# A change to a kernel

A Trainium2 kernel in Tile for eight cores. Each change is traced through the code before it is run; then its result is given, and at the end why.

## The inputs

From the reference program:

~~~python
kernel_name = 'mk_rec_standalone_d1_rec_r8_39ea29'
_drawn_inputs = setup_float32
def setup_float32(seed: int=0):
    np.random.seed(seed)
    _w = jnp.asarray
    def _rec_inputs():
        import jax
        import jax.numpy as jnp
        _rk = jax.random.key(0)
        r_features = jax.random.uniform(jax.random.fold_in(_rk, 1), (512, 2, 5128), jnp.float32, 0.0, 1)
        r_stm = 0.00782532 + 1.00527 * jax.random.normal(jax.random.fold_in(_rk, 2), (512, 2, 1), jnp.float32)
        return (r_features, r_stm)
    r_features, r_stm = _rec_inputs()
    def _L0_rec_setup():
        import jax, jax.numpy as jnp
        import numpy as np
        B, P, NUM_FEATURES, M = (512, 2, 5128, 512)
        key = jax.random.key(0)
        ks = jax.random.split(key, 8)
        return {'features': jax.random.uniform(ks[0], (B, P, NUM_FEATURES), dtype=jnp.float32), 'stm': jax.random.normal(ks[1], (B, P, 1), dtype=jnp.float32), 'W_ft': jax.random.normal(ks[2], (M, NUM_FEATURES), dtype=jnp.float32) * 0.01, 'b_ft': jax.random.normal(ks[3], (M,), dtype=jnp.float32) * 0.01, 'W1': jax.random.normal(ks[4], (32, 2 * M), dtype=jnp.float32) * 0.05, 'b1': jax.random.normal(ks[5], (32,), dtype=jnp.float32) * 0.05, 'W2': jax.random.normal(ks[6], (1, 32), dtype=jnp.float32) * 0.1, 'b2': jax.random.normal(ks[7], (1,), dtype=jnp.float32) * 0.1}
    _L0_rec_all = _L0_rec_setup()
    _L0_rec_in = {k: v for k, v in _L0_rec_all.items() if k in ('W_ft', 'b_ft', 'W1', 'b1', 'W2', 'b2')}
    del _L0_rec_all
    return {'r_features': r_features, 'r_stm': r_stm, 'L0_rec_W_ft': _L0_rec_in['W_ft'], 'L0_rec_b_ft': _L0_rec_in['b_ft'], 'L0_rec_W1': _L0_rec_in['W1'], 'L0_rec_b1': _L0_rec_in['b1'], 'L0_rec_W2': _L0_rec_in['W2'], 'L0_rec_b2': _L0_rec_in['b2']}
def setup_float32(seed=0):
    import zlib
    import numpy as np
    out = dict(_drawn_inputs(seed))
    spreads = {}
    factors = {'L0_rec_b_ft': 2.8}
    for name, (base, spread) in spreads.items():
        noise = np.random.default_rng([zlib.crc32(name.encode()), seed]).standard_normal(out[name].shape)
        drawn = base * np.exp(spread * noise) if base else spread * noise
        out[name] = jnp.asarray(drawn.astype(out[name].dtype))
    for name, factor in factors.items():
        out[name] = (out[name] * factor).astype(out[name].dtype)
    return out
def setup_inputs():
    return {k: jnp.asarray(v).astype(jnp.bfloat16) for k, v in setup_float32(0).items()}
~~~

## The kernel

This version passes the check below.

~~~python
from concourse import bass, mybir
from concourse.libnrt import (
    PhysicalAddress,
    get_dma_mask_from_physical,
    logical_to_physical_core_id,
)
from concourse.masks import make_identity
CHIP = 8
NODE = 128
AX = ("core_a", "core_b", "hbm")
KT = 5
FS = 641
PAIRS = [("A", 6), ("B", 4), ("C", 2)]
STEP = {2 * _j + _s: (_n, _q, _s) for _j, (_n, _q) in enumerate(PAIRS) for _s in range(2)}
STEP |= {6 + _h: ("s", 1, _h) for _h in range(2)}
QW, QO = 256, 96
LEAD = (0, 0, 0, QO)
def input_shard_spec():
    return {
        "L0_rec_W_ft": (None, AX),
        "r_stm": (AX, None, None),
    }
def _mask(src, dst, n):
    free = get_dma_mask_from_physical(src, dst)
    eng = [e for e in range(16) if free >> e & 1][:n]
    return sum(1 << e for e in eng), len(eng)
def kernel(tc, ins, outs):
    nc = tc.nc
    bf = mybir.dt.bfloat16
    f32 = mybir.dt.float32
    A = mybir.AluOpType
    ET = mybir.EngineType
    F = mybir.ActivationFunctionType
    X, W = ins["r_features"], ins["L0_rec_W_ft"]
    Xr = X[:, :, :].rearrange("b p f -> (b p) f")
    out = outs[0]
    with (
        tc.sbuf_pool(name="s", bufs=1) as pool,
        tc.psum_pool(name="ring", bufs=4) as ring,
        tc.psum_pool(name="pone", bufs=1) as pone,
    ):
        wn = [pool.tile([128, FS], bf, name=f"wn{mb}") for mb in range(4)]
        xn = pool.tile([128, 640], bf, name="xn")
        xa = pool.tile([128, 4, QO + QW], bf, name="xa")
        xp = {n: pool.tile([128, j, QO + QW], bf, name=f"xp{n}") for n, j in (("B0", 4), ("B1", 4), ("C", 8))}
        xb = pool.tile([128, 4, QO + QW], bf, name="xb")
        xo = pool.tile([128, 640], bf, name="xo")
        wt = pool.tile([128, KT, 512], bf, name="wt")
        xt = [pool.tile([128, KT, 128], bf, name=f"xt{i}") for i in range(8)]
        part = [pool.tile([128, 512], bf, name=f"part{s}") for s in range(6)]
        part += [pool.tile([128, 256], bf, name=f"part6{h}") for h in range(2)]
        recv = {f"{n}{j}": pool.tile([128, 512], bf, name=f"recv{n}{j}") for n, _ in PAIRS for j in range(2)}
        recv |= {f"s{h}": pool.tile([128, 256], bf, name=f"recvs{h}") for h in range(2)}
        sums = {n: pool.tile([128, 512], bf, name=f"sum{n}") for n in ("A", "B", "AB", "AC", "all")}
        ident = pool.tile([128, 128], bf, name="ident")
        diag = pool.tile([128, 128], bf, name="diag")
        junk = pool.tile([128, 512], bf, name="junk")
        xlt = pool.tile([9, 128], bf, name="xlt")
        stm_b = pool.tile([9, 128], bf, name="stm_b")
        xl9 = pool.tile([128, 128], bf, name="xl9")
        wl9 = pool.tile([128, 512], bf, name="wl9")
        wlr = pool.tile([1, 512], bf, name="wlr")
        stm_c = pool.tile([128, 1], bf, name="stm_c")
        stm_f = pool.tile([128, 1], f32, name="stm_f")
        w1n = pool.tile([128, 8, 32], bf, name="w1n")
        w1t = pool.tile([128, 8, 32], bf, name="w1t")
        b1r = pool.tile([1, 32], bf, name="b1r")
        b2r = pool.tile([64, 1], bf, name="b2r")
        w1s = pool.tile([128, 8, 32], bf, name="w1s")
        w2c = pool.tile([128, 32], bf, name="w2c")
        drop = pool.tile([64, 32], f32, name="drop")
        drops = pool.tile([64, 1], f32, name="drops")
        top = pool.tile([64, 33], f32, name="top")
        rise = [pool.tile([1, 33], bf, name=f"rise{j}") for j in range(2)]
        ones = pool.tile([1, 64], bf, name="ones")
        warm = pool.tile([1, 64], bf, name="warm")
        l1 = [pool.tile([128, 128], bf, name=f"l1{h}") for h in range(4)]
        l2w = pool.tile([64, 33], f32, name="l2w")
        res = pool.tile([64, 1], bf, name="res")
        gat = nc.dram_tensor("gat", [8, 64], bf)
        bank = [pone.tile([128, 512], f32, name=f"bank{h}") for h in range(4)]
        red = [t[:, 0:128] for t in bank]
        with tc.manual_schedule(engines={ET.PE, ET.DVE, ET.Activation, ET.SP, ET.Pool}):
            make_identity(nc, ident[:])
            nc.vector.memset(junk[:], 0.0)
            nc.vector.memset(ones[:], 1.0)
            nc.vector.memset(wl9[:], 0.0)
            def xor(p, s):
                return (p | s) - (p & s)
            def quarters(dst, row, n, qs=range(4), eng=nc.sync, p=None):
                for i in qs:
                    eng.dma_start(
                        out=dst[32 * i : 32 * i + 32, :, QO - LEAD[i] : QO - LEAD[i] + QW],
                        in_=Xr[bass.ds(row(p), n), bass.ds(p * FS + 160 * i - LEAD[i], QW)].rearrange(
                            "(j b) c -> b j c", b=32
                        ),
                    )
            def row(i):
                _, q, s = STEP[i]
                return (lambda p: xor(p, 1) * 128) if i == 6 else (lambda p: (6 - (p & 6) if q == 6 else xor(p & 6, q)) * 128 + 128 * s)
            pidp = nc.gpsimd.partition_id()
            quarters(xa, row(1), 128, [3], nc.gpsimd, pidp)
            quarters(xp["B0"], row(2), 128, range(2, 4), nc.gpsimd, pidp)
            quarters(xp["B1"], row(3), 128, range(2, 4), nc.gpsimd, pidp)
            quarters(xp["C"], row(4), 256, range(2, 4), nc.gpsimd, pidp)
            stm = ins["r_stm"][:, :, :].rearrange("b p o -> (b p o)")
            with tc.collective(
                replica_groups=[list(range(8))],
                shared_outs=[r[:] for r in recv.values()] + [gat[:], wl9[0:8, :]],
                sems=6,
            ) as cc:
                nc.vector.memset(xlt[:], 1.0)
                def load_w(mb, eng):
                    eng.dma_start(out=wn[mb][:], in_=W[128 * mb : 128 * mb + 128, :])
                load_w(0, nc.sync)
                load_w(1, nc.scalar)
                load_w(2, nc.scalar)
                nc.scalar.dma_start(out=stm_c[:], in_=stm.unsqueeze(1))
                pid = nc.sync.partition_id()
                f0 = pid * FS
                nc.sync.dma_start(out=xn[:], in_=Xr[bass.ds(row(0)(pid), 128), bass.ds(f0, 640)])
                nc.vector.memset(xl9[:], 0.0)
                nc.scalar.copy(warm[:], ones[:])
                nc.vector.memset(wn[3][:, 0:512], 0.0)
                load_w(3, nc.scalar)
                quarters(xa, row(1), 128, range(3), p=pid)
                quarters(xp["B0"], row(2), 128, range(2), p=pid)
                quarters(xp["B1"], row(3), 128, range(2), p=pid)
                quarters(xp["C"], row(4), 256, range(2), p=pid)
                quarters(xb, row(6), 128, p=pid)
                nc.sync.dma_start(out=xo[:], in_=Xr[bass.ds(pid * 128, 128), bass.ds(f0, 640)])
                nc.sync.dma_start(out=stm_b[:], in_=stm.unsqueeze(0).to_broadcast([9, 128]))
                nc.sync.dma_start(
                    out=xlt[0:8, :], in_=Xr[bass.ds(pid * 128, 128), 640 : 8 * FS : FS].rearrange("n r -> r n")
                )
                w1v = ins["L0_rec_W1"][:, :].rearrange("n (c i a) -> i n c a", i=4, a=32)
                nc.gpsimd.dma_start(out=wlr[:], in_=W[:, 640:641].rearrange("m o -> o m"))
                nc.gpsimd.dma_start(out=wl9[8:9, :], in_=ins["L0_rec_b_ft"][:].unsqueeze(0))
                for i in range(4):
                    nc.sync.dma_start(out=w1n[32 * i : 32 * i + 32], in_=w1v[i])
                for h in range(2):
                    nc.sync.dma_start(
                        out=w2c[64 * h : 64 * h + 64], in_=ins["L0_rec_W2"][:, :].to_broadcast([64, 32])
                    )
                nc.sync.dma_start(out=b1r[:], in_=ins["L0_rec_b1"][:].unsqueeze(0))
                nc.sync.dma_start(out=b2r[:], in_=ins["L0_rec_b2"][:].unsqueeze(0).to_broadcast([64, 1]))
                idle = ring.tile([128, 512], f32, name="acc")
                for w in (512, 512, 512, 512, 128):
                    nc.tensor.matmul(idle[:, 0:w], lhsT=junk[:, 0:128], rhs=junk[:, 0:w], start=True, stop=True)
                def transposes(src, dst, spec):
                    v = src[:, 0:640].rearrange("p (c k) -> p k c", k=KT)
                    for t, ks, copy in spec:
                        t = t[:].bitcast(bf)[:, 0 : 128 * len(ks)].rearrange("p (k c) -> p k c", c=128)
                        for k in ks:
                            nc.tensor.transpose(t[:, k - ks[0], :], v[:, k], ident[:])
                        copy(dst[:, ks[0] : ks[-1] + 1, :], t)
                def wcols(mb):
                    return wt[:, :, 128 * mb : 128 * mb + 128]
                def dve_xpose(dst, src):
                    v = src[:, :, QO : QO + 160].rearrange("p j (a k) -> p k j a", k=KT)
                    for k in range(KT):
                        nc.vector.transpose(dst[:, k, :], v[:, k])
                def acc():
                    return ring.tile([128, 512], f32, name="acc")
                def mm(a, i, lo=0, hi=512):
                    for k in range(KT):
                        nc.tensor.matmul(a, lhsT=xt[i][:, k, :], rhs=wt[:, k, lo:hi], start=k == 0, stop=k == KT - 1)
                def into_red(src, lo, dg, mb, last=False):
                    nc.tensor.matmul(
                        red[mb], lhsT=src[:, lo : lo + 128], rhs=dg, start=False, stop=last, skip_group_check=True
                    )
                sem = {n: cc.sems[j] for n, j in zip(recv, (0, 0, 1, 1, 2, 3, 4, 3))}
                cnt = {}
                def send(steps):
                    for arm in tc.SwitchCoreId([ET.Pool], n=2 * NODE):
                        par = arm.node_id_4 & 1
                        rank = arm.logical % CHIP
                        base = arm.logical % NODE - rank
                        src = arm.pa.phys % NODE
                        for i in steps:
                            if i == 3:
                                cc.remote_dma_broadcast_einops(
                                    wl9[0:8, :], wlr[:], remote_sem=sem["A0"], repeat="R p f -> S (R p) f"
                                )
                            n, q, s = STEP[i]
                            if n == "s":
                                to, slot = rank ^ 1, f"s{s}"
                            else:
                                to, slot = ((rank & 6) ^ q) + s, f"{n}{rank & 1}"
                            dst = logical_to_physical_core_id(base + to, par, trn_type="TRN2")
                            pa = PhysicalAddress.from_phys(dst)
                            mask, cnt[slot] = _mask(src, dst, 8 if q & 4 else 16)
                            cc.remote_dma(
                                recv[slot][:], part[i][:], remote_sem=sem[slot],
                                pid=pa.pnc, routing_id=pa.rid, dma_engine_mask=mask,
                            )
                def arrived(*names, more=0, also=()):
                    cc.wait_inc(
                        sem[names[0]], more + sum(cnt[n] for n in names), acquire=[recv[n][:] for n in names] + list(also)
                    )
                def add(dst, x, y):
                    nc.vector.tensor_tensor(dst[:], x[:], y[:], op=A.add)
                vcopy, scopy = nc.vector.tensor_copy, nc.scalar.copy
                lo, hi, full = range(0, 2), range(2, 5), range(0, 5)
                transposes(wn[0], wcols(0), [(bank[0], full, vcopy)])
                transposes(wn[1], wcols(1), [(bank[1], full, scopy)])
                transposes(wn[2], wcols(2), [(bank[2], full, vcopy)])
                transposes(xn, xt[0], [(bank[3], lo, scopy), (bank[0], hi, vcopy)])
                transposes(wn[3], wcols(3), [(bank[1], lo, scopy), (bank[2], hi, vcopy)])
                dve_xpose(xt[1], xa[:])
                a = acc()
                for h in range(2):
                    mm(a[:, 256 * h : 256 * h + 256], 0, 256 * h, 256 * h + 256)
                nc.scalar.copy(part[0][:], a[:])
                dve_xpose(xt[2], xp["B0"][:])
                dve_xpose(xt[3], xp["B1"][:])
                for i in range(1, 4):
                    if i == 3:
                        nc.scalar.copy(stm_f[:], stm_c[:])
                        nc.scalar.activation(diag[:], ident[:], F.Copy, scale=stm_f[:, 0:1])
                    a = acc()
                    mm(a[:], i)
                    nc.scalar.copy(part[i][:], a[:])
                for s in range(2):
                    dve_xpose(xt[4 + s], xp["C"][:, 4 * s : 4 * s + 4, :])
                dve_xpose(xt[6], xb[:])
                for i in range(4, 6):
                    a = acc()
                    mm(a[:], i)
                    nc.scalar.copy(part[i][:], a[:])
                v = xo[:].rearrange("p (c k) -> p k c", k=KT)
                for k in range(KT):
                    t = bank[k // 4][:, 128 * (k % 4) : 128 * (k % 4) + 128]
                    nc.tensor.matmul(t, lhsT=v[:, k], rhs=diag[:], start=True, stop=True)
                scopy(xt[7][:, 0:4, :], bank[0][:].rearrange("p (k c) -> p k c", c=128))
                for h in range(2):
                    a = acc()
                    mm(a[:, 0:256], 6, 256 * h, 256 * h + 256)
                    nc.scalar.copy(part[6 + h][:], a[:, 0:256])
                    if h == 0:
                        scopy(xt[7][:, 4, :], bank[1][:, 0:128])
                nc.scalar.activation(rise[1][:, 0:32], w2c[0:1], F.Relu, scale=-1.0)
                nc.scalar.activation(top[:, 0:32], w2c[0:64], F.Abs)
                nc.scalar.activation(drop[:], w2c[0:64], F.Relu, scale=-1.0, accum_out=drops[:])
                nc.scalar.activation(top[:, 32:33], drops[:], F.Identity, bias=b2r[:, 0:1], scale=-1.0)
                send(range(8))
                arrived("A0", "A1", more=16, also=[wl9[0:8, :]])
                arrived("B0", "B1")
                for n in ("C0", "s0"):
                    arrived(n)
                arrived("C1", "s1")
                for t in part[4:]:
                    nc.gpsimd.memset(t[0:1, 0:1], 0.0)
                nc.gpsimd.memset(rise[0][:, 32:33], 3e38)
                nc.gpsimd.memset(rise[1][:, 32:33], 0.0)
                nc.gpsimd.tensor_tensor(rise[0][:, 0:32], b1r[:], w2c[0:1], op=A.mult)
                add(sums["A"], recv["A0"], recv["A1"])
                nc.vector.tensor_tensor(xl9[0:9, :], xlt[:], stm_b[:], op=A.mult)
                add(sums["B"], recv["B0"], recv["B1"])
                add(sums["AB"], sums["A"], sums["B"])
                nc.vector.transpose(w1t[:].rearrange("p c n -> p (c n)"), w1n[:].rearrange("p c n -> p (c n)"))
                cols = [slice(256 * h, 256 * h + 256) for h in range(2)]
                for c in cols:
                    nc.vector.tensor_tensor(sums["AC"][:, c], sums["AB"][:, c], recv["C0"][:, c], op=A.add)
                for h, c in enumerate(cols):
                    nc.vector.tensor_tensor(sums["all"][:, c], sums["AC"][:, c], recv[f"s{h}"][:], op=A.add)
                    if h == 0:
                        nc.vector.tensor_tensor(
                            w1s[:], w1t[:], w2c[:].unsqueeze(1).to_broadcast([128, 8, 32]), op=A.mult
                        )
                ps2 = acc()[0:64, 0:33]
                def own(mb, ks):
                    for k in ks:
                        nc.tensor.matmul(
                            red[mb], lhsT=wt[:, k, 128 * mb : 128 * mb + 128], rhs=xt[7][:, k, :],
                            start=k == 0, stop=False, skip_group_check=True,
                        )
                def received(mb):
                    into_red(recv["C1"], 128 * mb, diag[:], mb)
                    into_red(sums["all"], 128 * mb, diag[:], mb, True)
                    nc.vector.tensor_scalar(l1[mb][:], red[mb], 0.0, 1.0, op0=A.max, op1=A.min)
                def layer1(mb):
                    for p in range(2):
                        nc.tensor.matmul(
                            ps2[:, 0:32], lhsT=l1[mb][:, p::2], rhs=w1s[:, 4 * p + mb, :],
                            start=False, stop=(mb == 3 and p == 1), skip_group_check=True,
                        )
                for mb in range(3):
                    own(mb, full)
                for mb in range(3):
                    into_red(wl9, 128 * mb, xl9[:], mb)
                own(3, range(0, 3))
                for mb in range(3):
                    received(mb)
                own(3, range(3, 5))
                into_red(wl9, 384, xl9[:], 3)
                received(3)
                for j in range(2):
                    nc.tensor.matmul(ps2, lhsT=ones[:], rhs=rise[j][:], start=j == 0, stop=False, skip_group_check=True)
                for mb in range(4):
                    layer1(mb)
                with nc.allow_low_precision("one rounding of a sum in f32"):
                    nc.vector.scalar_tensor_tensor(
                        l2w[:], ps2, 0.0, top[:], op0=A.max, op1=A.min, accum_out=res[:]
                    )
                for arm in tc.SwitchCoreId([ET.Pool], n=2 * NODE):
                    par = arm.node_id_4 & 1
                    rank = arm.logical % CHIP
                    base = arm.logical % NODE - rank
                    dst = logical_to_physical_core_id(base, par, trn_type="TRN2")
                    pa = PhysicalAddress.from_phys(dst)
                    mask, _ = _mask(arm.pa.phys % NODE, dst, 8)
                    cc.remote_dma(
                        gat[rank : rank + 1, :].rearrange("o n -> n o"), res[:], remote_sem=cc.sems[5],
                        pid=pa.pnc, routing_id=pa.rid, dma_engine_mask=mask,
                    )
                for arm in tc.SwitchCoreId([ET.Pool], n=2 * NODE):
                    if arm.logical % CHIP == 0:
                        cc.wait_inc(cc.sems[5], 64, acquire=[gat[:]])
        with tc.If(pid == 0):
            nc.sync.dma_start(out=out[:, :].rearrange("(r n) o -> r (n o)", r=8), in_=gat[:, :])
~~~

## The check

Each version is built for the chip and then run in the instruction-level simulator with its race detector on. The run must end, and the outputs must be finite and agree with the reference within bounds. A version can fail by a data race, a semaphore race, a deadlock, NaN or inf, wrong values, a read of memory that it has not written, or a refusal by the build. The simulator fills memory that was never written with NaN and refuses most reads of bytes that still belong to an earlier tile. Tile gives a tile its slot at its first write; tiles of one tag take their slots in the order in which the code first writes them, while other ready work may be reordered; a deadlock over slots is found when the kernel is built. The race detector takes semaphore waits and drains, with what follows from them, as order. Queue order serves between TensorE's matmuls and transposes, except in the row-tile case below; on another engine it does not order a compute instruction's write after an earlier compute instruction's read, whatever the distance. It also counts as data races, when nothing orders them, two engines on one PSUM bank and 32-partition quadrant, reads included; two matmuls from different row tiles of one tiling mode into one bank and quadrant; and two Pool instructions in which different Q7 cores both read or both write the same 16 partitions, the cores being counted from each operand's start partition. A wait on an engine's compute instruction covers its earlier compute instructions. Most reads of SBUF or PSUM bytes last written under another tensor's name are refused, padding included.

## Change 1, to the kernel above

~~~diff
--- before.py
+++ after.py
@@ -259,15 +259,12 @@
                 add(sums["B"], recv["B0"], recv["B1"])
                 add(sums["AB"], sums["A"], sums["B"])
                 nc.vector.transpose(w1t[:].rearrange("p c n -> p (c n)"), w1n[:].rearrange("p c n -> p (c n)"))
+                nc.gpsimd.tensor_tensor(w1s[:], w1t[:], w2c[:].unsqueeze(1).to_broadcast([128, 8, 32]), op=A.mult)
                 cols = [slice(256 * h, 256 * h + 256) for h in range(2)]
                 for c in cols:
                     nc.vector.tensor_tensor(sums["AC"][:, c], sums["AB"][:, c], recv["C0"][:, c], op=A.add)
                 for h, c in enumerate(cols):
                     nc.vector.tensor_tensor(sums["all"][:, c], sums["AC"][:, c], recv[f"s{h}"][:], op=A.add)
-                    if h == 0:
-                        nc.vector.tensor_tensor(
-                            w1s[:], w1t[:], w2c[:].unsqueeze(1).to_broadcast([128, 8, 32]), op=A.mult
-                        )
                 ps2 = acc()[0:64, 0:33]
                 def own(mb, ks):
                     for k in ks:
~~~

### Trace

1. The diff has two hunks of one move.
 - Added: `nc.gpsimd.tensor_tensor(w1s[:], w1t[:], w2c[:]...to_broadcast([128, 8, 32]), op=A.mult)`, placed after the DVE transpose that writes `w1t`. It reads `w1t` and `w2c` and writes `w1s`, all bf16 in SBUF.
 - Removed: the same product on `nc.vector`, issued at `h == 0` between the two halves of `sums["all"]`. No pool, tag, shape, PSUM bank or explicit semaphore changes.

2. Operand legality. `w1s` and `w1t` are [128, 8, 32] bf16; `w2c` is [128, 32], viewed as [128, 1, 32] and broadcast with step 0 in the middle dimension. All start at partition 0 in SBUF, so the rule that GpSimd cannot touch PSUM is not met. Partition comes from dim 0 alone. GpSimd elementwise multiply is already present: `nc.gpsimd.tensor_tensor(rise[0][:, 0:32], b1r[:], w2c[0:1], op=A.mult)`, on the same dtype. The new free size is 256 elements. No accumulation is involved, so no low-precision check arises.

3. Who writes the inputs? `w1n` is loaded by four DMAs, `w1n[32 * i : 32 * i + 32]`, i = 0..3, covering 128 partitions. The DVE transpose fills all 256 columns of `w1t`. `w2c` is loaded by two DMAs at 0..63 and 64..127. Both names are fully written earlier in code order. Tile derives cross-engine waits from recorded accesses: Pool waits on DVE for `w1t` and on the DMA for `w2c`. Closed for unwritten reads.

4. Who reads `w1s`? Only `rhs=w1s[:, 4 * p + mb, :]` in `layer1`, called after all `received(mb)`. First trip mb=0, p=0 reads slice 0; mid trip mb=2, p=0 reads slice 2; last mb=3, p=1 reads slice 7. The writer is now Pool, so PE needs a Pool wait, generated from the RAW record. `w1s` has one writer and bufs=1 with no reuse, so there is no WAR.

5. Can Pool stall forever? `manual_schedule` lists Pool among its engines, so Pool's queue takes code order: `send(range(8))`, the waits `arrived(...)`, then `memset`s, `rise` product, the new product, then the `SwitchCoreId` for `gat`. The new product waits for DVE's transpose. What stands before that transpose on DVE, after `send(range(8))` in the code: `add(sums["A"])`, `xl9`, `add(sums["B"])`, `add(sums["AB"])`. These need the arrivals A0, A1, B0, B1 and the wl9-related `also`, which all stand on Pool before the new product. They need nothing that Pool issues after it. The final send reads `res`, which needs `layer1`, which needs `w1s`, which stands earlier on Pool. No cycle.

6. Are the `arrived` waits on Pool or elsewhere? The lines do not name an engine in `cc.wait_inc`; the last one sits inside `SwitchCoreId([ET.Pool])`, which points to Pool. Either way the new product precedes the last block and follows the earlier waits, so the order above stands.

7. Pool neighbours and the core rule. Preceding Pool instructions are `memset(t[0:1, 0:1])` on `part[4:]`, `memset(rise[..][:, 32:33])`, and the `rise[0]` product, all on partition 0. Question: do different Q7 cores read or write the same 16 partitions? The counting starts from each operand's start partition. Each of these operands starts at 0, so core 0 serves partitions 0..15 in all of them; the new product starts at 0 and core k serves 16k..16k+15. Both `w2c[0:1]` and `w2c[:]` are read by core 0 on partitions 0..15. Same core, so no conflict. The early `make_identity` is also at start 0 with full partitions; the Trainium skill says core k owns those partitions.

8. Does the later Pool work clash? The remote DMA reads `res`, a different tensor, and waits on DVE. Descriptor generation does not touch `w1s`.

9. The removal on DVE. Did any later instruction lean on the removed one's wait? The removed op waited for `w2c`'s DMAs on DVE. Later DVE work: second half of `sums["all"]`, `l1`, `l2w`. `l2w` reads `top`, written by ACT, with its own recorded dependency. `sums["all"]` waits on `recv["s1"]` through its acquire. Also the removed op separated two adds of disjoint columns, 0..255 and 256..511, with no overlap. The `into_red` matmuls read `sums["all"]` through recorded waits. PE previously gained coverage of DVE up to `w1s`; `sums["all"]` second half and `l1` still come later on DVE.

10. Values. The product rounds once to bf16 from the same operands, whether on DVE or GpSimd; the skill says elementwise computes in fp32. Shared-port contention with DVE costs time only.

11. The riskiest access is PE's read of `w1s` after a Pool write, and Pool's wait on the `w1t` transpose; the recorded dependencies and the code order of step 5 close both. No fault was found on any schedule, so the forecast is a pass.

Verdict before the run: it passes the check (chance of passing: 89 in 100).

### Result

The version passed the check.

## Why change 1 passed

A near version read memory that it had not written, or went out of bounds:

~~~text
concourse.bass_interp.WorkerFailure: Worker process crashed during simulation: 1 (exit code 1), 2 (exit code 1), 3 (exit code 1), 4 (exit code 1), 5 (exit code 1), 6 (exit code 1), 7 (exit code 1), 8 (exit code 1)
Worker 1 raised RuntimeError: Attempt to read data for sbuf tensor w1s_158 (id: 61) accessed memory that's uninitialized
(The other workers' errors are in this exception's `raised`, and on stderr.)
~~~

From that version to this one:

~~~diff
--- before.py
+++ after.py
@@ -260,4 +260,5 @@
                 add(sums["AB"], sums["A"], sums["B"])
                 nc.vector.transpose(w1t[:].rearrange("p c n -> p (c n)"), w1n[:].rearrange("p c n -> p (c n)"))
+                nc.gpsimd.tensor_tensor(w1s[:], w1t[:], w2c[:].unsqueeze(1).to_broadcast([128, 8, 32]), op=A.mult)
                 cols = [slice(256 * h, 256 * h + 256) for h in range(2)]
                 for c in cols:
@@ -300,5 +301,4 @@
                         l2w[:], ps2, 0.0, top[:], op0=A.max, op1=A.min, accum_out=res[:]
                     )
-                nc.gpsimd.tensor_tensor(w1s[:], w1t[:], w2c[:].unsqueeze(1).to_broadcast([128, 8, 32]), op=A.mult)
                 for arm in tc.SwitchCoreId([ET.Pool], n=2 * NODE):
                     par = arm.node_id_4 & 1
~~~

The change moves the only writer of `w1s` from the Vector queue to the Pool queue. The easiest break is the matmul in `layer1`, which reads `rhs=w1s[:, 4 * p + mb, :]`.

Two facts of the code keep it right. The product is written after the transpose that fills `w1t` and before the loop that calls `layer1(mb)`, so the dependency tracking, which follows the code's order, gives Pool a wait on Vector and TensorE a wait on Pool.

The near version had the same instruction after the `l2w[:], ps2, 0.0, top[:]` instruction, beyond all eight matmuls. Nothing had written `w1s` when they were traced, so they had no writer to wait for; its run ended in "Attempt to read data for sbuf tensor w1s_158 (id: 61) accessed memory that's uninitialized". The hunk adding the line after the transpose and the hunk deleting the late line make up the whole difference.

The Pool queue does not lock either. Vector work up to the transpose needs received buffers from `send(range(8))`, which stands earlier on Pool on every core, and the final send of `res` stands later. The Pool neighbours and the product all start at partition 0, so the same Q7 core serves partitions 0 to 15 in each.

On a chip. No chip run of this version is shown, and a pass in the simulator leaves that open.

The trace in hindsight. The forecast was right. Steps 3 to 5 decided it: writer, readers and queue order.

Step 1, "two hunks": the diff has one.

Step 5 lists "the waits `arrived(...)`" in Pool's queue; `cc.wait_inc` by default executes nothing and holds later users of the acquired buffers. Its "wl9-related `also`" does hold: the count on that semaphore includes `more=16` for the broadcast into `wl9`, so `add(sums["A"], ...)` waits for that arrival too, although only TensorE reads `wl9`. Step 6, "which points to Pool", repeats that error about `cc.wait_inc`. The conclusion of no cycle survives, since the sends do stand earlier.

Step 7's account of `make_identity` rested on code not printed. The result leaves no data race between Pool neighbours reported.

To carry over. When a tile's only writer moves to another engine's queue, check that it stands in the code after the writers of its inputs and before its first reader, and that nothing ahead of it on the new queue needs its result.
